# Extending the TensorE diagonal-matmul drive to the first block of batch 1, with the row split between engines rebalanced in blocks 6 to 8

A Trainium2 kernel in raw Bass, reviewed for correctness before it was run.

## The reference

~~~python
import numpy as np
import jax
import jax.numpy as jnp
def _softmax(x, axis=-1):
    return jax.nn.softmax(x, axis=axis)
def _gelu(x):
    return jax.nn.gelu(x, approximate=True)
def _silu(x):
    return jax.nn.silu(x)
def _sigmoid(x):
    return jax.nn.sigmoid(x)
def _layernorm(x, axis=-1, eps=1e-05):
    m = jnp.mean(x, axis=axis, keepdims=True)
    v = jnp.var(x, axis=axis, keepdims=True)
    return (x - m) / jnp.sqrt(v + eps)
def _scatter_add(tgt, idx, src, axis=0):
    return tgt.at[idx].add(src)
def _segment_sum(src, seg, n):
    return jax.ops.segment_sum(src, seg, n)
kernel_name = 'mk_xattn_ffn_d1_seqx_r2_0ca223'
def setup_inputs(seed: int=0):
    np.random.seed(seed)
    _w = jnp.asarray
    def _rec_inputs():
        import jax
        import jax.numpy as jnp
        _rk = jax.random.key(seed)
        x = 4.136e-05 + 0.9999 * jax.random.normal(jax.random.fold_in(_rk, 1), (4, 1024, 1024), jnp.float32)
        _lenS = 1024 - jax.random.randint(jax.random.fold_in(_rk, 7), (4,), 0, max(1, 1024 // 4) + 1, jnp.int32)
        _lenS2 = 1024 - jax.random.randint(jax.random.fold_in(_rk, 8), (4,), 0, max(1, 1024 // 4) + 1, jnp.int32)
        _ctx_1024P = jax.random.normal(jax.random.fold_in(_rk, 11), (4, 16, 512), jnp.float32)
        _ctx_1024c = jax.random.dirichlet(jax.random.fold_in(_rk, 511), 0.3 * jnp.ones((16,), jnp.float32), (4, 1024))
        _ctx_1024t = jnp.einsum('bsk,bkd->bsd', _ctx_1024c, _ctx_1024P)
        _ctx_1024t = _ctx_1024t * jax.lax.rsqrt(jnp.mean(jnp.square(_ctx_1024t)) + 1e-12) * 0.953939
        ctx_1024 = -0.000292821 + 1.00034 * (_ctx_1024t + 0.3 * jax.random.normal(jax.random.fold_in(_rk, 611), (4, 1024, 512), jnp.float32))
        return (x, ctx_1024)
    x, ctx_1024 = _rec_inputs()
    def _L0_xattn_setup():
        import jax, jax.numpy as jnp
        import numpy as np
        import math
        B, L, DM = (2, 1024, 512)
        DS, DC, EXP = (16, 4, 2)
        DI = EXP * DM
        DR = math.ceil(DM / 16)
        DT_MIN, DT_MAX, DT_FLOOR = (0.001, 0.1, 0.0001)
        def _ssm_forward(hidden_states, z, in_proj_w, conv_w, conv_b, x_proj_w, dt_proj_w, dt_proj_b, A_log, D):
            b = hidden_states.shape[0]
            x = jnp.einsum('ed,bld->bel', in_proj_w, hidden_states)
            xp = jnp.pad(x, ((0, 0), (0, 0), (DC - 1, 0)))
            xc = jax.lax.conv_general_dilated(xp, conv_w[:, None, :], window_strides=(1,), padding='VALID', dimension_numbers=('NCH', 'OIH', 'NCH'), feature_group_count=DI)
            u = jax.nn.silu(xc + conv_b[None, :, None])
            x_dbl = jnp.einsum('ke,bel->bkl', x_proj_w, u)
            dt_lo = x_dbl[:, :DR]
            Bm = x_dbl[:, DR:DR + DS]
            Cm = x_dbl[:, DR + DS:]
            delta = jax.nn.softplus(jnp.einsum('er,brl->bel', dt_proj_w, dt_lo) + dt_proj_b[None, :, None])
            A = -jnp.exp(A_log)
            def step(state, xs):
                d_t, B_t, C_t, u_t = xs
                dA = jnp.exp(d_t[..., None] * A)
                state = state * dA + (d_t * u_t)[..., None] * B_t[:, None, :]
                y_t = jnp.einsum('ben,bn->be', state, C_t)
                return (state, y_t)
            xs = (jnp.moveaxis(delta, -1, 0), jnp.moveaxis(Bm, -1, 0), jnp.moveaxis(Cm, -1, 0), jnp.moveaxis(u, -1, 0))
            state0 = jnp.zeros((b, DI, DS), delta.dtype)
            _, ys = jax.lax.scan(step, state0, xs)
            y = jnp.moveaxis(ys, 0, -1)
            y = y + D[None, :, None] * u
            y = y * jax.nn.silu(z)
            return jnp.swapaxes(y, 1, 2)
        key = jax.random.key(seed)
        ks = jax.random.split(key, 8)
        hidden_states = jax.random.normal(ks[0], (B, L, DM), jnp.float32)
        z = jax.random.normal(ks[1], (B, DI, L), jnp.float32)
        in_proj_w = jax.random.normal(ks[2], (DI, DM), jnp.float32) * DM ** (-0.5)
        conv_w = jax.random.normal(ks[3], (DI, DC), jnp.float32) * DC ** (-0.5)
        conv_b = jnp.zeros((DI,), jnp.float32)
        x_proj_w = jax.random.normal(ks[4], (DR + 2 * DS, DI), jnp.float32) * DI ** (-0.5)
        dt_std = DR ** (-0.5)
        dt_proj_w = jax.random.uniform(ks[5], (DI, DR), jnp.float32, -dt_std, dt_std)
        dt = jnp.exp(jax.random.uniform(ks[6], (DI,), jnp.float32) * (math.log(DT_MAX) - math.log(DT_MIN)) + math.log(DT_MIN))
        dt = jnp.clip(dt, DT_FLOOR)
        dt_proj_b = dt + jnp.log(-jnp.expm1(-dt))
        A_log = jnp.log(jnp.broadcast_to(jnp.arange(1, DS + 1, dtype=jnp.float32), (DI, DS)))
        D = jnp.ones((DI,), jnp.float32)
        return dict(hidden_states=hidden_states, z=z, in_proj_w=in_proj_w, conv_w=conv_w, conv_b=conv_b, x_proj_w=x_proj_w, dt_proj_w=dt_proj_w, dt_proj_b=dt_proj_b, A_log=A_log, D=D)
    _L0_xattn_all = _L0_xattn_setup()
    _L0_xattn_in = {k: v for k, v in _L0_xattn_all.items() if k in ('in_proj_w', 'conv_w', 'conv_b', 'x_proj_w', 'dt_proj_w', 'dt_proj_b', 'A_log', 'D')}
    del _L0_xattn_all
    def _L0_ffn_setup():
        import jax, jax.numpy as jnp
        import numpy as np
        B, S, D_IN, D_OUT = (4, 1024, 1024, 1024)
        E, R, TOP_K = (8, 8, 2)
        ALPHA = 16.0
        SCALE = ALPHA / R
        key = jax.random.key(seed)
        ks = jax.random.split(key, 6)
        x = jax.random.normal(ks[0], (B, S, D_IN), dtype=jnp.float32)
        W_base = jax.random.normal(ks[1], (D_OUT, D_IN), dtype=jnp.float32) / np.sqrt(D_IN)
        b_base = jax.random.normal(ks[2], (D_OUT,), dtype=jnp.float32) * 0.01
        W_router = jax.random.normal(ks[3], (E, D_IN), dtype=jnp.float32) / np.sqrt(D_IN)
        A_w = jax.random.normal(ks[4], (E, R, D_IN), dtype=jnp.float32) / np.sqrt(D_IN)
        B_w = jax.random.normal(ks[5], (E, D_OUT, R), dtype=jnp.float32) * 0.02
        return {'x': x, 'W_base': W_base, 'b_base': b_base, 'W_router': W_router, 'A_w': A_w, 'B_w': B_w}
    _L0_ffn_all = _L0_ffn_setup()
    _L0_ffn_in = {k: v for k, v in _L0_ffn_all.items() if k in ('W_base', 'b_base', 'W_router', 'A_w', 'B_w')}
    del _L0_ffn_all
    return {'x': x, 'ctx_1024': ctx_1024, 'L0_xattn_in_proj_w': _L0_xattn_in['in_proj_w'], 'L0_xattn_conv_w': _L0_xattn_in['conv_w'], 'L0_xattn_conv_b': _L0_xattn_in['conv_b'], 'L0_xattn_x_proj_w': _L0_xattn_in['x_proj_w'], 'L0_xattn_dt_proj_w': _L0_xattn_in['dt_proj_w'], 'L0_xattn_dt_proj_b': _L0_xattn_in['dt_proj_b'], 'L0_xattn_A_log': _L0_xattn_in['A_log'], 'L0_xattn_D': _L0_xattn_in['D'], 'L0_ffn_W_base': _L0_ffn_in['W_base'], 'L0_ffn_b_base': _L0_ffn_in['b_base'], 'L0_ffn_W_router': _L0_ffn_in['W_router'], 'L0_ffn_A_w': _L0_ffn_in['A_w'], 'L0_ffn_B_w': _L0_ffn_in['B_w']}
def reference(x, ctx_1024, L0_xattn_in_proj_w, L0_xattn_conv_w, L0_xattn_conv_b, L0_xattn_x_proj_w, L0_xattn_dt_proj_w, L0_xattn_dt_proj_b, L0_xattn_A_log, L0_xattn_D, L0_ffn_W_base, L0_ffn_b_base, L0_ffn_W_router, L0_ffn_A_w, L0_ffn_B_w):
    import jax
    import jax.numpy as jnp
    def _L0_xattn_ref(hidden_states, z, in_proj_w, conv_w, conv_b, x_proj_w, dt_proj_w, dt_proj_b, A_log, D):
        import jax, jax.numpy as jnp
        import numpy as np
        import math
        B, L, DM = (2, 1024, 512)
        DS, DC, EXP = (16, 4, 2)
        DI = EXP * DM
        DR = math.ceil(DM / 16)
        DT_MIN, DT_MAX, DT_FLOOR = (0.001, 0.1, 0.0001)
        def _ssm_forward(hidden_states, z, in_proj_w, conv_w, conv_b, x_proj_w, dt_proj_w, dt_proj_b, A_log, D):
            b = hidden_states.shape[0]
            x = jnp.einsum('ed,bld->bel', in_proj_w, hidden_states)
            xp = jnp.pad(x, ((0, 0), (0, 0), (DC - 1, 0)))
            xc = jax.lax.conv_general_dilated(xp, conv_w[:, None, :], window_strides=(1,), padding='VALID', dimension_numbers=('NCH', 'OIH', 'NCH'), feature_group_count=DI)
            u = jax.nn.silu(xc + conv_b[None, :, None])
            x_dbl = jnp.einsum('ke,bel->bkl', x_proj_w, u)
            dt_lo = x_dbl[:, :DR]
            Bm = x_dbl[:, DR:DR + DS]
            Cm = x_dbl[:, DR + DS:]
            delta = jax.nn.softplus(jnp.einsum('er,brl->bel', dt_proj_w, dt_lo) + dt_proj_b[None, :, None])
            A = -jnp.exp(A_log)
            def step(state, xs):
                d_t, B_t, C_t, u_t = xs
                dA = jnp.exp(d_t[..., None] * A)
                state = state * dA + (d_t * u_t)[..., None] * B_t[:, None, :]
                y_t = jnp.einsum('ben,bn->be', state, C_t)
                return (state, y_t)
            xs = (jnp.moveaxis(delta, -1, 0), jnp.moveaxis(Bm, -1, 0), jnp.moveaxis(Cm, -1, 0), jnp.moveaxis(u, -1, 0))
            state0 = jnp.zeros((b, DI, DS), delta.dtype)
            _, ys = jax.lax.scan(step, state0, xs)
            y = jnp.moveaxis(ys, 0, -1)
            y = y + D[None, :, None] * u
            y = y * jax.nn.silu(z)
            return jnp.swapaxes(y, 1, 2)
        return _ssm_forward(hidden_states, z, in_proj_w, conv_w, conv_b, x_proj_w, dt_proj_w, dt_proj_b, A_log, D)
    def _L0_ffn_ref(x, W_base, b_base, W_router, A_w, B_w):
        import jax, jax.numpy as jnp
        import numpy as np
        B, S, D_IN, D_OUT = (4, 1024, 1024, 1024)
        E, R, TOP_K = (8, 8, 2)
        ALPHA = 16.0
        SCALE = ALPHA / R
        y = jnp.einsum('bsd,od->bso', x, W_base) + b_base
        logits = jnp.einsum('bsd,ed->bse', x, W_router)
        topk_vals, topk_idx = jax.lax.top_k(logits, TOP_K)
        gates = jax.nn.softmax(topk_vals, axis=-1)
        h = jnp.einsum('bsd,erd->bser', x, A_w)
        expert_outs = jnp.einsum('bser,eor->bseo', h, B_w) * SCALE
        topk_outs = jnp.take_along_axis(expert_outs, topk_idx[..., None], axis=2)
        fused = jnp.sum(topk_outs * gates[..., None], axis=2)
        return y + fused
    x = x + _L0_xattn_ref(ctx_1024, _layernorm(x, axis=-1), L0_xattn_in_proj_w, L0_xattn_conv_w, L0_xattn_conv_b, L0_xattn_x_proj_w, L0_xattn_dt_proj_w, L0_xattn_dt_proj_b, L0_xattn_A_log, L0_xattn_D)
    x = x + _L0_ffn_ref(_layernorm(x, axis=-1), L0_ffn_W_base, L0_ffn_b_base, L0_ffn_W_router, L0_ffn_A_w, L0_ffn_B_w)
    return x
_drawn_inputs = setup_inputs
def setup_inputs(seed=0):
    import zlib
    import numpy as np
    out = dict(_drawn_inputs(seed))
    spreads = {'L0_xattn_conv_b': (0.0, 0.1), 'L0_xattn_D': (1.0, 0.2)}
    factors = {'L0_xattn_dt_proj_w': 4.907, 'L0_ffn_b_base': 8.0}
    for name, (base, spread) in spreads.items():
        noise = np.random.default_rng([zlib.crc32(name.encode()), seed]).standard_normal(out[name].shape)
        drawn = base * np.exp(spread * noise) if base else spread * noise
        out[name] = jnp.asarray(drawn.astype(out[name].dtype))
    for name, factor in factors.items():
        out[name] = (out[name] * factor).astype(out[name].dtype)
    return out
~~~

## The kernel before

This version passed the check below.

Parts that the change does not touch are left out, as marked.

~~~python
import concourse.bass as bass
from concourse import mybir
from collections import namedtuple
from contextlib import ExitStack
B, L, DM, DI, DS, DR = 4, 1024, 512, 1024, 16, 32
P = 128
NE = DI // P
NK = DM // P
NC = 4
H = 512
NEX, RANK = 8, 8
NH = NEX * RANK
NT = B * L // P
NBLK = B * NE
SCALE = 16.0 / RANK
EPS = 1e-5
HUGE = 3.4028234663852886e38
FP32, BF16 = mybir.dt.float32, mybir.dt.bfloat16
ALU = mybir.AluOpType
ACT = mybir.ActivationFunctionType
LOGEXP, SILU, SOFT = "natural_log_exp_and_others", "silu_and_others", "softplus"
LATE = 9
FIRST_SPLITS = 6
FIRST_TAIL = NBLK - LATE
RING, DECAYS, STATES, PRODS, DRIVES = 4, 4, 3, 3, 2
DIAGONALS_AT = {(NBLK - NE - 1, 12): (B - 1, 4), (NBLK - NE, 2): (B - 1, 8), (NBLK - NE, 6): (B - 1, 13)}
DECAY_AT = [(n - 2) % DS for n in range(DS)]
DECAY_AT[12] = DECAY_AT[13] = 10
FRONT = [[(0, 0), (0, 1), (1, 0)], [(1, 1), (2, 0), (2, 1)], [(3, 0), (3, 1)], [(4, 0), (4, 1), (5, 0)],
         [(5, 1), (6, 0), (6, 1)], [(7, 0), (7, 1)], [], []]
def front_halves():
    table = []
    for E in range(NBLK):
        b, r = E // NE, E % NE
        table.append([((b + 1) * NE + c, h) for c, h in FRONT[r]] if b + 1 < B else [])
    return table
HALVES = front_halves()
HALF_INDEX = {u: i for i, u in enumerate(u for row in HALVES for u in row)}
SPREAD_OUT = (((2, 3, 4, 4), (5, 6, 7, 8), (9, 10, 11, 12)), (6, 10, 14), (6, 10, 15))
IN_ONE_GO = (((5,), (8,), (12,)), (7, 10, 14), (7, 10, 15))
IN_TWOS = (((3, 3, 5, 5), (6, 6, 8, 8), (10, 10, 11, 11)), (6, 9, 13), (7, 10, 14))
def front_plan(E):
    if ON_PE[E] and len(HALVES[E]):
        return IN_TWOS
    return SPREAD_OUT if E < LATE and E % NE < NE - 1 else IN_ONE_GO
def gate_at(E):
    if E % NE == NE - 1 and E // NE + 1 < B:
        return (5, 6) if E // NE + 1 in DIAGONALS else (4, 5)
    return ((3, 4) if E < NE else (4, 5)) if ON_PE[E] else (2, 3)
def sizes_at(E):
    if E % NE == NE - 1 and E // NE + 1 < B:
        return (7, 8) if E // NE + 1 in DIAGONALS else (6, 7)
    return ((1, 2) if E < NE else (2, 3)) if ON_PE[E] else (0, 1)
COMPLETE = [[U for U, h in (HALVES[E - 1][2:] if E else []) + HALVES[E][:2] if h == 1] for E in range(NBLK)]
B_ROWS = (1, 3, 6, 8, 11, 14)
DIAGONALS = {0: (3, 5, 8, 10, 13), B - 1: (4, 8, 13)}
ON_PE = [DIAGONALS.get(E // NE, ()) if E else () for E in range(NBLK)]
POOL_ROWS = {0: (1, 6, 11, 14), B - 1: (1, 6, 11, 14)}
ON_POOL = [(1, 6, 14) if E == NE - 1 else POOL_ROWS[E // NE] if ON_PE[E] else tuple(n for n in B_ROWS if n != 8 or len(HALVES[E]) > 1) for E in range(NBLK)]
P_STEPS = [(E, n) for E in range(NBLK) for n in ON_POOL[E]]
K_STEPS = [(E, n) for E in range(NBLK) for n in ON_PE[E]]
R_STEPS = [(E, n) for E in range(NBLK) for n in range(DS) if n not in ON_POOL[E]]
D_STEPS = [s for s in R_STEPS if s not in K_STEPS]
FIRST_PIECE = 2
PIECES = [range(len(DIAGONALS[0]) * 4 * i // (DS - FIRST_PIECE), len(DIAGONALS[0]) * 4 * (i + 1) // (DS - FIRST_PIECE))
          for i in range(DS - FIRST_PIECE)]
P_INDEX = {s: i for i, s in enumerate(P_STEPS)}
K_INDEX = {s: i for i, s in enumerate(K_STEPS)}
R_INDEX = {s: i for i, s in enumerate(R_STEPS)}
D_INDEX = {s: i for i, s in enumerate(D_STEPS)}
P_BEFORE = [sum(len(ON_POOL[e]) for e in range(E)) for E in range(NBLK + 1)]
K_BEFORE = [sum(len(ON_PE[e]) for e in range(E)) for E in range(NBLK + 1)]
R_BEFORE = [DS * E - P_BEFORE[E] for E in range(NBLK + 1)]
D_BEFORE = [R_BEFORE[E] - K_BEFORE[E] for E in range(NBLK + 1)]
T_BEFORE = [sum(bool(ON_PE[e]) for e in range(E)) for E in range(NBLK + 1)]
SPREAD = tuple(n for n in range(DS) if any(s[1] == n for s in D_STEPS))
Places = namedtuple("Places", "turned routed gates masks sums xnT")
def after(engine, semaphore, count):
    if count <= 0:
        return
    engine.wait_ge(semaphore, count)
def half(h):
    return slice(h * H, (h + 1) * H)
def program(nc, t_in, out):
    u_d, yy_d = (nc.dram_tensor(name, (B, DI, L), FP32, kind="Internal").ap() for name in ("u_d", "yy_d"))
    bc_d = nc.dram_tensor("bc_d", (B, 2 * DS, L), FP32, kind="Internal").ap()
    x_rows, u_rows, yy_tiles, out_tiles = (
        dram.rearrange("b (k p) l -> (b k) p l", p=P) for dram in (t_in["x"], u_d, yy_d, out))
    with ExitStack() as stack:
        def sb(name, shape, dt=FP32):
            return stack.enter_context(nc.sbuf_tensor(name, shape, dt))
        def sem(name):
            return stack.enter_context(nc.semaphore(name))
# ... lines 94 to 97 left out
        ctx = sb("ctx", [P, NK, L])
        conv = sb("conv", [P, 2, L])
        xd = sb("xd", [P, L])
        parts = sb("parts", [96, 2, L], BF16)
# ... lines 102 to 104 left out
        bT = sb("bT", [P, NE, 2 * DS])
        sel = sb("sel", [96, len(SPREAD), P], BF16)
        c_rows = sb("c_rows", [P, RING, L])
        b_rows = sb("b_rows", [P, len(B_ROWS), L])
# ... lines 109 to 130 left out
        row = [stack.enter_context(nc.psum_tensor(f"row{i}", [P, L], FP32)) for i in range(2)]
        y_ps = stack.enter_context(nc.psum_tensor("y_ps", [P, L], FP32))
        bank_a = stack.enter_context(nc.psum_tensor("bank_a", [P, H], FP32))
        bank_b = stack.enter_context(nc.psum_tensor("bank_b", [P, H], FP32))
        NHX = NH + NEX
# ... lines 136 to 147 left out
        c_in = [sem(f"c_in{i}") for i in range(RING)]
        b_in = [sem(f"b_in{i}") for i in range(len(B_ROWS))]
        u_out = [sem(f"u_out{i}") for i in range(2)]
        res_out = [sem(f"res_out{h}") for h in range(2)]
# ... lines 152 to 161 left out
        first_split = sem("first_split")
        b_turned, bT_ready, diagonal_ready, du_turned, duT_ready = (sem(n) for n in (
            "b_turned", "bT_ready", "diagonal_ready", "du_turned", "duT_ready"))
        dt_ready, v_copied, delta_ready, du_ready = (sem(n) for n in ("dt_ready", "v_copied", "delta_ready", "du_ready"))
        gsum_ready, gmean_ready, gsq_ready, glnvar_ready, grstd_ready, gbias_ready, sz_ready, gate_turned, gate_copied = (
            sem(n) for n in ("gsum_ready", "gmean_ready", "gsq_ready", "glnvar_ready", "grstd_ready", "gbias_ready",
                             "sz_ready", "gate_turned", "gate_copied"))
        a_step, skip_ready, skip_used, b_ready, pool_drive, dve_drive, decay_ready, scan_done, prod_ready, summed, yy_ready = (
            sem(n) for n in ("a_step", "skip_ready", "skip_used", "b_ready", "pool_drive", "dve_drive", "decay_ready",
                             "scan_done", "prod_ready", "summed", "yy_ready"))
        x1_tail = sem("x1_tail")
# ... lines 173 to 177 left out
                             "egap_ready", "esum_ready"))
        gate1_ready, mask_ready, gm_ready, g_ready, g_turned, gT_ready, o_ready, res_ready = (
            sem(n) for n in ("gate1_ready", "mask_ready", "gm_ready", "g_ready", "g_turned", "gT_ready", "o_ready", "res_ready"))
        def scan_of(step):
            return step[0] * DS + step[1] + 1
        def x1_place(j):
            if j <= FIRST_TAIL:
                return x1[:, j % 2, :]
            return ctx[:, j - FIRST_TAIL - 1, :] if j <= FIRST_TAIL + NK else c_rows[:, j - FIRST_TAIL - 1 - NK, :]
        def yy_place(j):
            k = j - FIRST_TAIL - 1
            return b_rows[:, k, :] if k < len(B_ROWS) else drive_rows[:, k - len(B_ROWS), :]
        def front_bank(E, i):
            return bank_a if front_plan(E) is not IN_ONE_GO and i != 1 else bank_b
        def diagonal(b, n):
            if b == 0:
                return w_o[:, DIAGONALS[0].index(n), :]
            return (b_rows[:, 1, :], b_rows[:, 3, :], conv[:, 0, :])[DIAGONALS[b].index(n)]
        def duT(E):
            return w_o[:, len(DIAGONALS[0]), :] if E < NE else conv[:, 1, :]
        def du_bank(E, h):
            return bank_a if E < NE and h == 1 else bank_b
        def diagonals_before(b, n):
            return (DIAGONALS[b].index(n) + 1 if n is not None else 0) + (len(DIAGONALS[0]) if b else 0)
        block = stack.enter_context(nc.Block())
        @block.sync
        def _(sp):
            def load_ctx(b, k):
                if b == 1:
                    sp.wait_ge(x0_ready, NE)
                elif b > 1:
                    sp.wait_ge(us_used, (b - 1) * 2 * NE)
                sp.dma_start(ctx[:, k, :], t_in["ctx"][b, :, k, :]).then_inc(ctx_in[k], 16)
            def load_w_in(U):
                if U >= 2:
                    if U - 2 < NE:
                        sp.wait_ge(x0_ready, U - 1)
                    else:
                        sp.wait_ge(x_ready, HALF_INDEX[U - 2, 1] + 1)
# ... lines 217 to 220 left out
            def store_u(U):
                sp.wait_ge(u_ready, U + 1)
                sp.dma_start(u_rows[U], decay[:, U % DECAYS, :] if U < NE else conv[:, U % 2, :]).then_inc(u_out[U % 2], 16)
            def load_us(b, s):
                if s == 0:
# ... lines 226 to 232 left out
                sp.wait_ge(u_out[E % 2], 16 * (E // 2 + 1))
                after(sp, skip_used, E)
                sp.dma_start(skip[:, :], u_rows[E]).then_inc(u_again_in, 16)
            def store_bc(b):
                sp.wait_ge(xd_copied, 2 * b + 2)
                sp.dma_start(bc_d[b], xd[0:2 * DS, :]).then_inc(bc_out, 16)
            def load_c(q):
                if q >= NBLK * DS:
                    return
                b, n = q // (NE * DS), q % DS
                sp.wait_ge(bc_out, 16 * (b + 1))
                after(sp, prod_ready, q - RING + 1)
                sp.dma_start(c_rows[:, q % RING, :], bc_d[b, DS + n:DS + n + 1, :].to_broadcast([P, L])).then_inc(c_in[q % RING], 16)
            def load_b(b, i):
                sp.wait_ge(bc_out, 16 * (b + 1))
                if (b * NE, B_ROWS[i]) not in P_INDEX:
                    return
                last = max([0] + [P_INDEX[s] + 1 for s in P_STEPS if s[0] < b * NE and s[1] == B_ROWS[i]])
                after(sp, pool_drive, last)
                sp.dma_start(b_rows[:, i, :], bc_d[b, B_ROWS[i]:B_ROWS[i] + 1, :].to_broadcast([P, L])).then_inc(b_in[i], 16)
            def store_yy(E):
                b, e = E // NE, E % NE
                sp.wait_ge(yy_ready, E + 1)
                sp.dma_start(yy_d[b, :, e * P:(e + 1) * P].rearrange("(k p) c -> p k c", p=P),
                             yy[:, :].rearrange("p (k c) -> p k c", c=P)).then_inc(yy_out, 16)
            def load_x(j):
                if j <= FIRST_TAIL:
                    after(sp, x1_ready, 16 * j)
                    for h in range(2):
                        after(sp, res_out[h], 16 * (j - 1))
                elif j <= FIRST_TAIL + NK:
# ... lines 264 to 297 left out
            for i in range(1, RING - 1):
                load_c(i)
            for i in range(2, len(B_ROWS)):
                load_b(0, i)
            def section(E, m):
                b, r, j = E // NE, E % NE, E - LATE
                load_c(E * DS + m + RING - 1)
                last = r == NE - 1 and b + 1 < B
                if last:
                    if m == 4:
                        store_bc(b + 1)
                    for i, n in enumerate(B_ROWS):
                        if m == max(n + 1, 6 + i):
                            load_b(b + 1, i)
                if E == 1 and m == 0:
                    sp.dma_start(w_ra[:, :, :], t_in["w_ra"]).then_inc(dense_in, 16)
                if E == NE and m in range(DS - NE, DS):
                    if m == DS - NE:
                        sp.wait_ge(b_ready, R_INDEX[K_STEPS[K_BEFORE[NE] - 1]] + 1)
                    sp.dma_start(w_o[:, m - (DS - NE), :], t_in["w_o"][:, m - (DS - NE), :]).then_inc(dense_in, 16)
                if m == 2 and j >= 1:
                    store_half(j - 1, 1)
                if m == 3:
                    if E:
                        store_yy(E - 1)
                    if j >= -1:
                        load_x(j + 1)
                if m == (5 if gate_at(E) != (2, 3) else 4) and E + 1 < NBLK:
                    load_xrow(E + 1)
                if m == 7 and E + 1 < NBLK:
                    load_u_again(E + 1)
                for i, at in enumerate((7, 10, 14)):
                    if m == at and len(HALVES[E]) > i and HALVES[E][i][1] == 1 and HALVES[E][i][0] + 2 < NBLK:
                        load_w_in(HALVES[E][i][0] + 2)
                if m == 13:
                    for U in COMPLETE[E]:
# ... lines 334 to 366 left out
        def _(pe):
            freed = [None]
            freed_a = [None]
            def take_bank_a():
                if freed_a[0] is not None:
                    pe.wait_ge(*freed_a[0])
            def take_bank_b():
                if freed[0] is not None:
                    pe.wait_ge(*freed[0])
            def project(E, i, ks):
                U, h = HALVES[E][i]
# ... lines 378 to 390 left out
                if NK - 1 in ks:
                    last.then_inc(x_ready, 1)
                    (freed_a if bank is bank_a else freed)[0] = conv_done, HALF_INDEX[U, h] + 1
            def dt_half(E, h):
                take_bank_b()
                pe.wait_ge(xd_copied, 2 * (E // NE) + h + 1)
                nc.tensor.matmul(bank_b[:, :], w_bdt[96:96 + DR, E % NE * P:(E % NE + 1) * P], xd[96:96 + DR, half(h)],
                                 start=True, stop=True).then_inc(dt_ready, 1)
                freed[0] = v_copied, 2 * E + h - 1
            def turn_gate(E, h):
                take_bank_b()
                if h == 0:
                    pe.wait_ge(sz_ready, E + 1)
                for c in range(NE // 2):
                    last = nc.tensor.transpose(bank_b[:, c * P:(c + 1) * P], xrow[:, h * H + c * P:h * H + (c + 1) * P], ident[:, :])
                last.then_inc(gate_turned, 1)
                freed[0] = gate_copied, 2 * E + h + 1
            def reduce_u(b, h, cs):
                if 0 in cs:
                    take_bank_b()
                for c in cs:
                    pe.wait_ge(us_in[c], 16 * (2 * (b - 1) + h + 1))
                    last = nc.tensor.matmul(bank_b[:, :], w_x[:, c, :], ctx[:, c // 2, half(c % 2)], start=(c == 0), stop=(c == NE - 1))
                    last.then_inc(us_used, 1)
                if NE - 1 in cs:
                    freed[0] = xd_copied, 2 * b + h + 1
            def spread(E, n):
                q = E * DS + n
                if E == 0 and n == 0:
                    pe.wait_ge(first_split, FIRST_SPLITS)
                elif n == 0 and E % NE == 0:
                    pe.wait_ge(split_done, E // NE)
                after(pe, scan_done, q - 1)
                for h in range(2):
                    last = nc.tensor.matmul(row[n % 2][:, half(h)], sel[:, SPREAD.index(n), :], parts[:, E // NE % 2, half(h)], start=True, stop=True)
                last.then_inc(b_ready, 1)
            def turn_b(b, bank):
                if b == 0:
                    take_bank_a()
                else:
                    take_bank_b()
                pe.wait_ge(xd_copied, 2 * b + 2)
                for c in range(NE):
                    last = nc.tensor.transpose(bank[:, c * 2 * DS:(c + 1) * 2 * DS], xd[0:2 * DS, c * P:(c + 1) * P], ident[0:2 * DS, 0:2 * DS])
                last.then_inc(b_turned, 1)
                (freed_a if b == 0 else freed)[0] = bT_ready, 1 if b == 0 else 2
            def turn_du(E, h):
                bank = du_bank(E, h)
                if bank is bank_a:
                    take_bank_a()
                else:
                    take_bank_b()
                if h == 0:
                    pe.wait_ge(du_ready, E + 1)
                for c in range(NE // 2):
                    last = nc.tensor.transpose(bank[:, c * P:(c + 1) * P], du[:, E % 2, h * H + c * P:h * H + (c + 1) * P], ident[:, :])
                last.then_inc(du_turned, 1)
                (freed_a if bank is bank_a else freed)[0] = duT_ready, 2 * T_BEFORE[E] + h + 1
            def times_b(E, n):
                b, q = E // NE, E * DS + n
                pe.wait_ge(diagonal_ready, diagonals_before(b, n))
                pe.wait_ge(duT_ready, 2 * T_BEFORE[E] + 2)
                pe.wait_ge(scan_done, q - 1)
                for c in range(NE):
                    at = slice(c * P, (c + 1) * P)
                    last = nc.tensor.matmul(row[n % 2][:, at], duT(E)[:, at], diagonal(b, n)[:, at], start=True, stop=True)
                last.then_inc(b_ready, 1)
            def turn_into_y(source, first, last_one):
                for i in range(NE):
                    last = nc.tensor.matmul(y_ps[:, i * P:(i + 1) * P], source[:, i * P:(i + 1) * P], ident[:, :],
                                            start=(first and i % (H // P) == 0), stop=last_one, is_transpose=True, skip_group_check=True)
                return last
            def add_skip(E):
                pe.wait_ge(skip_ready, E + 1)
# ... lines 465 to 471 left out
            def turn(j, i, at, single):
                if i == 0:
                    pe.wait_ge(xn_ready, j + 1)
                if not single:
                    pe.wait_ge(xnT_ready, 2 * j - 1 + i)
                elif i == 0:
# ... lines 478 to 564 left out
            def section(E, m):
# ... lines 566 to 574 left out
                if last and m < 4:
                    reduce_u(b + 1, 1, range(2 * m, 2 * m + 2))
                if last and b + 1 in DIAGONALS and m == 4:
                    turn_b(b + 1, bank_b)
                if m in gate_at(E):
                    turn_gate(E, gate_at(E).index(m))
                if m in sizes_at(E) and E + 1 < NBLK:
                    dt_half(E + 1, sizes_at(E).index(m))
                if dense and m in (2, 3):
                    turn(j, m - 2, beside, True)
# ... lines 585 to 588 left out
                for i, at in enumerate(front_plan(E)[0]):
                    if m in at and len(HALVES[E]) > i and m < 9:
                        project(E, i, [k for k in range(NK) if at[k % len(at)] == m])
                if r == NE - 2 and b + 1 < B and 5 <= m <= 8:
                    if ON_PE[E]:
                        cs = {6: range(3), 7: range(3, 5), 8: range(5, NE)}.get(m, ())
                    else:
                        cs = range(2 * (m - 5), 2 * (m - 5) + 2)
                    reduce_u(b + 1, 0, cs)
                if dense:
                    at = (6, 8, 9, 10) if ON_PE[E] else (6, 7, 9, 10)
                    if m in at:
                        k = 2 * at.index(m)
                        product(j, 0, [k, k + 1], beside, True)
                    if m == 11:
# ... lines 604 to 606 left out
                for i, at in enumerate(front_plan(E)[0]):
                    if m in at and len(HALVES[E]) > i and m >= 9:
                        project(E, i, [k for k in range(NK) if at[k % len(at)] == m])
                if dense:
                    if m >= 13:
                        product(j, 1, range(2 * (m - 13), NE if m == 15 else 2 * (m - 13) + 2), beside, True)
                    if m == 15:
                        experts(j, 1, beside)
                if q >= 2 and m != 2:
                    if m == 3:
                        add_up(q - 3)
                    add_up(q - 2)
                if m == 6:
                    add_skip(E)
                if m == 15 and E + 1 < NBLK and ON_PE[E + 1]:
                    turn_du(E + 1, 0)
                    if E + 1 < NE:
                        turn_du(E + 1, 1)
                if m == 0 and E >= NE and ON_PE[E]:
                    turn_du(E, 1)
            for E in range(NBLK):
                for m in range(DS):
                    section(E, m)
            add_up(NBLK * DS - 2)
            add_up(NBLK * DS - 1)
            pe.wait_ge(scan_done, NBLK * DS)
            for i in range(2):
                turn(FIRST_TAIL, i, alone_at(FIRST_TAIL), False)
            route(FIRST_TAIL, alone_at(FIRST_TAIL))
            for j in range(FIRST_TAIL, NT):
                here, then, more = alone_at(j), alone_at(j + 1), j + 1 < NT
                product(j, 0, range(NE), here, False)
                turn_gates(j, here, False)
                product(j, 1, range(3), here, False)
# ... lines 641 to 650 left out
        def _(act):
# ... lines 652 to 678 left out
            def take_gate(E, h):
                act.wait_ge(gate_turned, 2 * E + h + 1)
                after(act, yy_ready, E)
                nc.scalar.activation(gate[:, half(h)], bank_b[:, :], ACT.Copy).then_inc(gate_copied, 1)
            def take_v(E, h):
                act.wait_ge(dt_ready, 2 * E + h + 1)
# ... lines 685 to 696 left out
            def begin_conv(E, i):
# ... lines 698 to 700 left out
                if h == 0:
                    if U >= NE + 2:
                        act.wait_ge(u_out[U % 2], 16 * (U // 2))
                    nc.scalar.activation(conv[:, U % 2, H:H + NC - 1], bias.to_broadcast([P, NC - 1]), ACT.Copy)
                act.wait_ge(x_ready, HALF_INDEX[U, h] + 1)
                new = slice(0, H) if h == 0 else slice(H + NC - 1, L)
                last = nc.scalar.activation(conv[:, U % 2, new], front_bank(E, i)[:, (NC - 1) * h:], ACT.Identity, bias=bias, scale=tap)
                if h == 0:
                    last.then_inc(conv_begun, 1)
                else:
                    act.wait_ge(conv_done, HALF_INDEX[U, 0] + 1)
                    for t in range(NC - 1):
                        column = conv[:, U % 2, H + t:H + t + 1]
                        last = nc.scalar.activation(column, front_bank(E, i)[:, t:t + 1], ACT.Identity, bias=column, scale=tap)
                    last.then_inc(conv_begun, 1)
            def finish_u(U):
                if U >= NE:
                    act.wait_ge(conv_done, HALF_INDEX[U, 1] + 1)
                    u = conv[:, U % 2, :]
                else:
                    act.wait_ge(first_done, U + 1)
                    u = decay[:, U % DECAYS, :]
                nc.scalar.activation(u, u, ACT.Silu).then_inc(u_ready, 1)
            def take_xd(b, h):
# ... lines 725 to 729 left out
                else:
# ... lines 731 to 733 left out
                    after(act, split_rest2, b - 1)
                source = y_ps[:, half(h)] if b == 0 else bank_b[:, :]
                nc.scalar.activation(xd[:, half(h)], source, ACT.Copy).then_inc(xd_copied, 1)
            def split_first(b):
                act.wait_ge(xd_copied, 2 * b + 2)
                after(act, b_ready, R_BEFORE[(b - 1) * NE])
                nc.scalar.activation(parts[:, b % 2, :], xd[0:96, :], ACT.Copy).then_inc(split_high, 1)
            def split_second(b):
                act.wait_ge(split_rest, b)
                for p in (32, 64):
                    last = nc.scalar.activation(parts[p:p + 32, b % 2, :], xd[p:p + 32, :], ACT.Copy)
                last.then_inc(split_mid, 1)
            def split_third(b):
                act.wait_ge(split_rest2, b)
                nc.scalar.activation(parts[64:96, b % 2, :], xd[64:96, :], ACT.Copy).then_inc(split_done, 1)
            def take_bT(b, bank):
                act.wait_ge(b_turned, 1 if b == 0 else 2)
                if b:
                    act.wait_ge(diagonal_ready, len(DIAGONALS[0]))
                nc.scalar.activation(bT[:, :, :], bank[:, 0:NE * 2 * DS], ACT.Copy).then_inc(bT_ready, 1)
            def make_diagonal(b, n, cs):
                act.wait_ge(bT_ready, 1 if b == 0 else 2)
                if b and 0 in cs:
                    act.wait_ge(u_out[0], 16 * NBLK // 2)
                    act.wait_ge(pool_drive, P_BEFORE[b * NE])
                for c in cs:
                    last = nc.scalar.activation(diagonal(b, n)[:, c * P:(c + 1) * P], ident[:, :], ACT.Copy, scale=bT[:, c, n:n + 1])
                if NE - 1 in cs:
                    last.then_inc(diagonal_ready, 1)
            def take_du(E, h):
                act.wait_ge(du_turned, 2 * T_BEFORE[E] + h + 1)
                if T_BEFORE[E]:
                    act.wait_ge(b_ready, R_INDEX[K_STEPS[K_BEFORE[E] - 1]] + 1)
                if E == (B - 1) * NE:
                    act.wait_ge(u_out[1], 16 * NBLK // 2)
                nc.scalar.activation(duT(E)[:, half(h)], du_bank(E, h)[:, :], ACT.Copy).then_inc(duT_ready, 1)
            def make_decay(E, n):
                q = E * DS + n
                if n == 0:
                    act.wait_ge(delta_ready, E + 1)
                if (E, n) in P_INDEX:
                    after(act, scan_done, q - 1)
                    to = row[n % 2]
                else:
                    i = R_INDEX[E, n]
                    if i >= DECAYS:
                        act.wait_ge(scan_done, scan_of(R_STEPS[i - DECAYS]))
# ... lines 781 to 881 left out
            def section(E, m):
                b, r, j = E // NE, E % NE, E - LATE
                dense = j >= 0
                for i, at in enumerate(front_plan(E)[1]):
                    if m == at and len(HALVES[E]) > i:
                        begin_conv(E, i)
                if (E, m + 1) in P_INDEX:
                    make_decay(E, m + 1)
                for n in range(DS):
                    step = (E if n >= 2 else E + 1, n)
                    if DECAY_AT[n] == m and step in R_INDEX:
                        make_decay(*step)
                if m == 0:
                    scale_skip(E)
                if m == 0 and ON_PE[E]:
                    take_du(E, 0)
                if m == (0 if E < NE else 1) and ON_PE[E]:
                    take_du(E, 1)
                if dense and m == 7:
                    exp_gap(j)
                last = r == NE - 1 and b + 1 < B
                if not last and m - 1 in sizes_at(E) and E + 1 < NBLK:
                    take_v(E + 1, sizes_at(E).index(m - 1))
                if last and m == 4:
                    take_xd(b + 1, 1)
                    split_first(b + 1)
                if last and b + 1 in DIAGONALS and m == 5:
                    take_bT(b + 1, bank_b)
                if E == 0 and m == 1:
                    take_bT(0, bank_a)
                if dense and m in (3, 4):
                    take_turned(j, m - 3, beside, True)
                if m - 1 in gate_at(E):
                    take_gate(E, gate_at(E).index(m - 1))
                if last and m - 1 in sizes_at(E):
                    take_v(E + 1, sizes_at(E).index(m - 1))
                if last and m == 7:
                    split_second(b + 1)
# ... lines 920 to 939 left out
                if dense and m == 11:
                    take_gates(j, beside)
                if (E, m) in DIAGONALS_AT:
                    make_diagonal(*DIAGONALS_AT[E, m], range(NE))
                if E == 0 and m >= FIRST_PIECE:
                    for k in PIECES[m - FIRST_PIECE]:
# ... lines 946 to 979 left out
        def _(dve):
# ... lines 981 to 1012 left out
            def drive(E, n):
                if n == 0:
                    dve.wait_ge(du_ready, E + 1)
                dve.wait_ge(b_ready, R_INDEX[E, n] + 1)
                nc.vector.tensor_tensor(row[n % 2][:, :], du[:, E % 2, :], row[n % 2][:, :], ALU.mult).then_inc(dve_drive, 1)
            def scan(E, n):
# ... lines 1019 to 1023 left out
                else:
                    i = R_INDEX[E, n]
                    if (E, n) in K_INDEX:
                        dve.wait_ge(b_ready, i + 1)
                    else:
                        dve.wait_ge(dve_drive, D_INDEX[E, n] + 1)
# ... lines 1030 to 1087 left out
            def section(E, m):
# ... lines 1089 to 1101 left out
                if dense and m == 10:
                    if r == NE - 2 and b + 1 < B:
                        dve.wait_ge(xd_copied, 2 * (b + 1) + 1)
                    elif len(HALVES[E]) > 1:
                        dve.wait_ge(conv_done, HALF_INDEX[HALVES[E][1]] + 1)
                    elif r == NE - 1 and b + 1 < B:
                        dve.wait_ge(v_copied, 2 * (E + 1))
# ... lines 1109 to 1132 left out
        def _(pool):
            def make_du(E):
                pool.wait_ge(delta_ready, E + 1)
                pool.wait_ge(u_again_in, 16 * (E + 1))
                after(pool, dve_drive, D_BEFORE[max(E - 1, 0)])
                after(pool, du_turned, 2 * T_BEFORE[max(E - 1, 0)])
                nc.gpsimd.tensor_tensor(du[:, E % 2, :], delta[:, E % 2, :], skip[:, :], ALU.mult).then_inc(du_ready, 1)
            def drive(E, n):
                i, k = P_INDEX[E, n], B_ROWS.index(n)
                if n == B_ROWS[0]:
                    pool.wait_ge(du_ready, E + 1)
                pool.wait_ge(b_in[k], 16 * (E // NE + 1))
                if i >= DRIVES:
                    pool.wait_ge(scan_done, scan_of(P_STEPS[i - DRIVES]))
                nc.gpsimd.tensor_tensor(drive_rows[:, i % DRIVES, :], du[:, E % 2, :], b_rows[:, k, :], ALU.mult).then_inc(pool_drive, 1)
            def product(q):
                pool.wait_ge(c_in[q % RING], 16 * (q // RING + 1))
                pool.wait_ge(scan_done, q + 1)
                after(pool, summed, q - PRODS + 1)
                nc.gpsimd.tensor_tensor(prod[:, q % PRODS, :], state[:, q % STATES, :], c_rows[:, q % RING, :], ALU.mult).then_inc(prod_ready, 1)
            def add_x(j, h):
                if h == 0:
                    pool.wait_ge(x_tail[j - FIRST_TAIL - 1], 16)
                    pool.wait_ge(yy_tail[j - FIRST_TAIL - 1], 16)
                x = x1_place(j)[:, half(h)]
                nc.gpsimd.tensor_tensor(x, x, yy_place(j)[:, half(h)], ALU.add).then_inc(x1_tail, 1)
            def add_yy(j, stored):
                pool.wait_ge(x_in, 16 * (j + 1))
                pool.wait_ge(yy_out, 16 * stored)
                nc.gpsimd.dma_start(x1_place(j), yy_tiles[j], accum_op=ALU.add).then_inc(x1_ready, 16)
            def split_rest_of(b, first):
                if first:
                    pool.wait_ge(split_high, b)
                    pool.wait_ge(bc_out, 16 * (b + 1))
                    if b in DIAGONALS:
                        pool.wait_ge(b_turned, 2)
                else:
                    pool.wait_ge(split_mid, b)
                nc.gpsimd.tensor_tensor(xd[0:96, :], xd[0:96, :], parts[:, b % 2, :], ALU.subtract).then_inc(split_rest if first else split_rest2, 1)
            make_du(0)
            drive(0, B_ROWS[0])
            def section(E, m):
                b, r, j = E // NE, E % NE, E - LATE
                step = (E + (m + 2) // DS, (m + 2) % DS)
                if step in P_INDEX:
                    drive(*step)
                product(E * DS + m)
                if j >= -1 and m == 6:
                    add_yy(j + 1, E if r == 0 else E - 1)
                if r == NE - 1 and b + 1 < B and m in (6, 8):
                    split_rest_of(b + 1, m == 6)
# ... lines 1184 to 1191 left out
def kernel(**inputs):
# ... lines 1193 to 1197 left out
    bc = w_x[DR:]
    pick = np.zeros((96, len(SPREAD), P), np.float32)
    for k, n in enumerate(SPREAD):
        pick[n::32, k, :] = 1.0
    def by_partition(columns):
        return columns.reshape(NE, P, -1).transpose(1, 0, 2)
    w_bdt = np.zeros((P, DI), np.float32)
    w_bdt[0:NH] = i["L0_ffn_B_w"].transpose(0, 2, 1).reshape(NH, DI)
# ... lines 1206 to 1223 left out
    for name, a in arrays.items():
        arrays[name] = a = np.ascontiguousarray(a)
        t[name] = nc.dram_tensor(f"in_{name}", a.shape, mybir.dt.from_np(a.dtype), kind="ExternalInput").ap()
    out = nc.dram_tensor("out", (B, L, DI), FP32, kind="ExternalOutput").ap()
# ... lines 1228 to 1231 left out
~~~

## The change

In batches 0 and 3 some scan drives are already formed on TensorE, by multiplying a transposed `du` with a diagonal matrix of one B row. The change does the same for rows 3, 5 and 8 of block 8, the first block of batch 1. It reuses the batch 0 slots of `w_o` before the real `w_o` weights are loaded. In the last two blocks of batch 0 it thins out the TensorE and GpSimd rows, so that ScalarE has time to build the new diagonals and the old slots fall free early. The waits become general counts over the batches that have diagonals.

~~~diff
--- before.py
+++ after.py
@@ -22,9 +22,10 @@
 LATE = 9
 FIRST_SPLITS = 6
 FIRST_TAIL = NBLK - LATE
 RING, DECAYS, STATES, PRODS, DRIVES = 4, 4, 3, 3, 2
-DIAGONALS_AT = {(NBLK - NE - 1, 12): (B - 1, 4), (NBLK - NE, 2): (B - 1, 8), (NBLK - NE, 6): (B - 1, 13)}
+DIAGONALS_AT = {(NE - 1, 12): (1, 3), (NE - 1, 14): (1, 5), (NE, 3): (1, 8),
+                (NBLK - NE - 1, 12): (B - 1, 4), (NBLK - NE, 2): (B - 1, 8), (NBLK - NE, 6): (B - 1, 13)}
 DECAY_AT = [(n - 2) % DS for n in range(DS)]
 DECAY_AT[12] = DECAY_AT[13] = 10
 FRONT = [[(0, 0), (0, 1), (1, 0)], [(1, 1), (2, 0), (2, 1)], [(3, 0), (3, 1)], [(4, 0), (4, 1), (5, 0)],
          [(5, 1), (6, 0), (6, 1)], [(7, 0), (7, 1)], [], []]
@@ -45,19 +46,20 @@
     return SPREAD_OUT if E < LATE and E % NE < NE - 1 else IN_ONE_GO
 def gate_at(E):
     if E % NE == NE - 1 and E // NE + 1 < B:
         return (5, 6) if E // NE + 1 in DIAGONALS else (4, 5)
-    return ((3, 4) if E < NE else (4, 5)) if ON_PE[E] else (2, 3)
+    return ((3, 4) if E <= NE else (4, 5)) if ON_PE[E] else (2, 3)
 def sizes_at(E):
     if E % NE == NE - 1 and E // NE + 1 < B:
         return (7, 8) if E // NE + 1 in DIAGONALS else (6, 7)
-    return ((1, 2) if E < NE else (2, 3)) if ON_PE[E] else (0, 1)
+    return ((1, 2) if E <= NE else (2, 3)) if ON_PE[E] else (0, 1)
 COMPLETE = [[U for U, h in (HALVES[E - 1][2:] if E else []) + HALVES[E][:2] if h == 1] for E in range(NBLK)]
 B_ROWS = (1, 3, 6, 8, 11, 14)
-DIAGONALS = {0: (3, 5, 8, 10, 13), B - 1: (4, 8, 13)}
-ON_PE = [DIAGONALS.get(E // NE, ()) if E else () for E in range(NBLK)]
-POOL_ROWS = {0: (1, 6, 11, 14), B - 1: (1, 6, 11, 14)}
-ON_POOL = [(1, 6, 14) if E == NE - 1 else POOL_ROWS[E // NE] if ON_PE[E] else tuple(n for n in B_ROWS if n != 8 or len(HALVES[E]) > 1) for E in range(NBLK)]
+DIAGONALS = {0: (3, 5, 8, 10, 13), 1: (3, 5, 8), B - 1: (4, 8, 13)}
+FEWER = {**{E: () for E in range(NE + 1, 2 * NE)}, 0: (), NE - 2: (3, 5, 13), NE - 1: (5, 8, 10, 13)}
+ON_PE = [FEWER.get(E, DIAGONALS.get(E // NE, ())) for E in range(NBLK)]
+POOL_ROWS = {0: (1, 6, 11, 14), 1: (1, 6, 11, 14), B - 1: (1, 6, 11, 14)}
+ON_POOL = [(1, 14) if E == NE - 1 else (1, 6, 14) if E == NE - 2 else POOL_ROWS[E // NE] if ON_PE[E] else tuple(n for n in B_ROWS if n != 8 or len(HALVES[E]) > 1) for E in range(NBLK)]
 P_STEPS = [(E, n) for E in range(NBLK) for n in ON_POOL[E]]
 K_STEPS = [(E, n) for E in range(NBLK) for n in ON_PE[E]]
 R_STEPS = [(E, n) for E in range(NBLK) for n in range(DS) if n not in ON_POOL[E]]
 D_STEPS = [s for s in R_STEPS if s not in K_STEPS]
@@ -189,17 +191,19 @@
             return b_rows[:, k, :] if k < len(B_ROWS) else drive_rows[:, k - len(B_ROWS), :]
         def front_bank(E, i):
             return bank_a if front_plan(E) is not IN_ONE_GO and i != 1 else bank_b
         def diagonal(b, n):
-            if b == 0:
-                return w_o[:, DIAGONALS[0].index(n), :]
+            if b < B - 1:
+                return w_o[:, DIAGONALS[b].index(n), :]
             return (b_rows[:, 1, :], b_rows[:, 3, :], conv[:, 0, :])[DIAGONALS[b].index(n)]
         def duT(E):
-            return w_o[:, len(DIAGONALS[0]), :] if E < NE else conv[:, 1, :]
+            return w_o[:, len(DIAGONALS[0]), :] if E <= NE else conv[:, 1, :]
         def du_bank(E, h):
-            return bank_a if E < NE and h == 1 else bank_b
+            return bank_a if E <= NE and h == 1 else bank_b
         def diagonals_before(b, n):
-            return (DIAGONALS[b].index(n) + 1 if n is not None else 0) + (len(DIAGONALS[0]) if b else 0)
+            return DIAGONALS[b].index(n) + 1 + sum(len(DIAGONALS[e]) for e in DIAGONALS if e < b)
+        def batches_turned(b):
+            return sum(e <= b for e in DIAGONALS)
         block = stack.enter_context(nc.Block())
         @block.sync
         def _(sp):
             def load_ctx(b, k):
@@ -244,9 +248,9 @@
                 after(sp, prod_ready, q - RING + 1)
                 sp.dma_start(c_rows[:, q % RING, :], bc_d[b, DS + n:DS + n + 1, :].to_broadcast([P, L])).then_inc(c_in[q % RING], 16)
             def load_b(b, i):
                 sp.wait_ge(bc_out, 16 * (b + 1))
-                if (b * NE, B_ROWS[i]) not in P_INDEX:
+                if not any((E, B_ROWS[i]) in P_INDEX for E in range(b * NE, b * NE + NE)):
                     return
                 last = max([0] + [P_INDEX[s] + 1 for s in P_STEPS if s[0] < b * NE and s[1] == B_ROWS[i]])
                 after(sp, pool_drive, last)
                 sp.dma_start(b_rows[:, i, :], bc_d[b, B_ROWS[i]:B_ROWS[i] + 1, :].to_broadcast([P, L])).then_inc(b_in[i], 16)
@@ -312,9 +316,9 @@
                 if E == 1 and m == 0:
                     sp.dma_start(w_ra[:, :, :], t_in["w_ra"]).then_inc(dense_in, 16)
                 if E == NE and m in range(DS - NE, DS):
                     if m == DS - NE:
-                        sp.wait_ge(b_ready, R_INDEX[K_STEPS[K_BEFORE[NE] - 1]] + 1)
+                        sp.wait_ge(b_ready, R_INDEX[K_STEPS[K_BEFORE[NE + 1] - 1]] + 1)
                     sp.dma_start(w_o[:, m - (DS - NE), :], t_in["w_o"][:, m - (DS - NE), :]).then_inc(dense_in, 16)
                 if m == 2 and j >= 1:
                     store_half(j - 1, 1)
                 if m == 3:
@@ -432,9 +436,9 @@
                 pe.wait_ge(xd_copied, 2 * b + 2)
                 for c in range(NE):
                     last = nc.tensor.transpose(bank[:, c * 2 * DS:(c + 1) * 2 * DS], xd[0:2 * DS, c * P:(c + 1) * P], ident[0:2 * DS, 0:2 * DS])
                 last.then_inc(b_turned, 1)
-                (freed_a if b == 0 else freed)[0] = bT_ready, 1 if b == 0 else 2
+                (freed_a if b == 0 else freed)[0] = bT_ready, batches_turned(b)
             def turn_du(E, h):
                 bank = du_bank(E, h)
                 if bank is bank_a:
                     take_bank_a()
@@ -619,11 +623,11 @@
                 if m == 6:
                     add_skip(E)
                 if m == 15 and E + 1 < NBLK and ON_PE[E + 1]:
                     turn_du(E + 1, 0)
-                    if E + 1 < NE:
+                    if E + 1 <= NE:
                         turn_du(E + 1, 1)
-                if m == 0 and E >= NE and ON_PE[E]:
+                if m == 0 and E > NE and ON_PE[E]:
                     turn_du(E, 1)
             for E in range(NBLK):
                 for m in range(DS):
                     section(E, m)
@@ -746,15 +750,17 @@
             def split_third(b):
                 act.wait_ge(split_rest2, b)
                 nc.scalar.activation(parts[64:96, b % 2, :], xd[64:96, :], ACT.Copy).then_inc(split_done, 1)
             def take_bT(b, bank):
-                act.wait_ge(b_turned, 1 if b == 0 else 2)
+                act.wait_ge(b_turned, batches_turned(b))
                 if b:
-                    act.wait_ge(diagonal_ready, len(DIAGONALS[0]))
+                    act.wait_ge(diagonal_ready, diagonals_before(b, DIAGONALS[b][0]) - 1)
                 nc.scalar.activation(bT[:, :, :], bank[:, 0:NE * 2 * DS], ACT.Copy).then_inc(bT_ready, 1)
             def make_diagonal(b, n, cs):
-                act.wait_ge(bT_ready, 1 if b == 0 else 2)
-                if b and 0 in cs:
+                act.wait_ge(bT_ready, batches_turned(b))
+                if b == 1 and 0 in cs:
+                    act.wait_ge(b_ready, R_INDEX[NE - 1, 8] + 1)
+                if b == B - 1 and 0 in cs:
                     act.wait_ge(u_out[0], 16 * NBLK // 2)
                     act.wait_ge(pool_drive, P_BEFORE[b * NE])
                 for c in cs:
                     last = nc.scalar.activation(diagonal(b, n)[:, c * P:(c + 1) * P], ident[:, :], ACT.Copy, scale=bT[:, c, n:n + 1])
@@ -894,9 +900,9 @@
                 if m == 0:
                     scale_skip(E)
                 if m == 0 and ON_PE[E]:
                     take_du(E, 0)
-                if m == (0 if E < NE else 1) and ON_PE[E]:
+                if m == (0 if E <= NE else 1) and ON_PE[E]:
                     take_du(E, 1)
                 if dense and m == 7:
                     exp_gap(j)
                 last = r == NE - 1 and b + 1 < B
@@ -1164,9 +1170,9 @@
                 if first:
                     pool.wait_ge(split_high, b)
                     pool.wait_ge(bc_out, 16 * (b + 1))
                     if b in DIAGONALS:
-                        pool.wait_ge(b_turned, 2)
+                        pool.wait_ge(b_turned, batches_turned(b))
                 else:
                     pool.wait_ge(split_mid, b)
                 nc.gpsimd.tensor_tensor(xd[0:96, :], xd[0:96, :], parts[:, b % 2, :], ALU.subtract).then_inc(split_rest if first else split_rest2, 1)
             make_du(0)
~~~

## The check

The check is the build for the chip, then a run in the instruction-level simulator with its race detector on. The run must end, and the outputs must be finite and agree with the reference within bounds. The ways it can end:

A. it passes
B. a data race: two accesses to the same memory (SBUF, PSUM or DRAM) that nothing orders, a PSUM bank conflict among them
C. a semaphore race: a wait that different increments can meet, or an increment or clear that is not ordered with a wait and can change what the wait sees
D. deadlock or hang: instructions wait on each other for ever, whether the build finds the cycle, the simulator stops, or the run times out
E. NaN or inf turns up in an output or on the way
F. wrong values: finite, but they differ from the reference by more than the check allows
G. a read of memory that was never written or still holds another tile's data, or an access out of bounds
H. the build refuses the kernel: no space, an operand or instruction that the hardware rules do not allow, or a check of the builder such as low-precision accumulation
I. the chip stops the program with an error

## The review, before the run

**Resulting tables.** `ON_PE` is (3,5,8,10,13) for blocks 1–5, (3,5,13) for 6, (5,8,10,13) for 7, (3,5,8) for 8, empty for 9–23 and (4,8,13) for 24–31. `ON_POOL` is (1,6,14) for 6, (1,14) for 7 and (1,6,11,14) for 8.

**Diagonal slots in `w_o`.** Batch 1 takes slots 0, 1 and 2.
- Their last batch 0 readers are (6,3), (7,5) and (7,8).
- `act.wait_ge(b_ready, R_INDEX[NE - 1, 8] + 1)` follows all three, because TensorE issues steps in order. (7,8) is in `R_STEPS`, so the lookup is valid.
- (1,3) and (1,5) are made at (7,12) and (7,14), and (1,8) at (8,3), each before its use in block 8.

**`duT` in slot 5.** `take_du(8)` waits for `K_STEPS[K_BEFORE[8] - 1]`, which is (7,13), the last reader. The weight DMA at `E == NE` now waits for `K_STEPS[K_BEFORE[NE + 1] - 1]`, which is (8,8). That is the last reader of both the diagonals and `duT`. SP reaches this wait with C rows loaded through (8,11), so (8,8) does not depend on a later SP instruction.

**Counts.**
- `b_turned` and `bT_ready` reach 1, 2 and 3 for batches 0, 1 and 3, which matches `batches_turned`.
- `diagonal_ready` is 5 after batch 0. `times_b` waits for 6, 7, 8 in batch 1 and for 9, 10, 11 in batch 3. `take_bT` waits for 5 and then 8.
- `T_BEFORE[8]` is 7, so block 8 waits for `duT_ready` 16. `T_BEFORE[24]` is 8.

**B rows.** (8,3) and (8,8) have left `P_INDEX`, but blocks 9 and later still use both rows. The `any(...)` in `load_b` keeps those loads, so `b_in[k]` still reaches `16 * (E // NE + 1)`. Batch 3 still skips rows 3 and 8, whose buffers hold diagonals.

**`xd` and `bT`.** `turn_b(1, bank_b)` reads `xd` after `xd_copied` 4. GpSimd overwrites `xd` only after `b_turned` 2, because `b in DIAGONALS` now holds for 1. The next `take_xd` follows `split_rest2`.

**Banks in block 7.** `bank_b` passes through `reduce_u` (0–3), `turn_b` (4), `turn_gate` (5, 6) and `dt_half` (7, 8). ScalarE empties it at 4, 5, 6, 7, 8 and 9. Block 23 already uses this order. `load_xrow(8)` at SP section 5 waits for a TensorE instruction of section 6, whose chain needs nothing later from SP.

**Banks in block 8.** `turn_du(8,0)` uses `bank_b` and `turn_du(8,1)` uses `bank_a`, both at (7,15). `take_du` takes both at (8,0). Then `dt_half` runs at 1 and 2, the gate at 3 and 4, and the projections under `IN_TWOS`. This is the layout of block 1. The tests in `du_bank`, `duT`, the TensorE section and the ScalarE section all changed together to `<= NE` or `> NE`.

**Decay ring.** Row 11 becomes an R step in block 6, so decay 13, made at section 10, waits for scan (6,9). Block 7 already had that dependency. Row 6 in block 7 makes decay 6 wait for scan (7,2), which is harmless.

**Numerics.** The product is the fp32 `du` times B through a diagonal, as in batch 0. `bT` is filled before the residual subtraction alters `xd`.

**Least trust.** Step (7,6) becomes a D step, so `SPREAD` now contains 6 and has 14 entries. `sel` grows by 256 bytes per partition. SBUF is evidently tight, since `w_o`, `conv` and `b_rows` are all borrowed as scratch, and the allocations left out prevent an exact sum. The contents are right: `pick[n::32, k, :]` and `SPREAD.index(n)` follow the new tuple. A second small risk is a call of `diagonals_before` with `None` in omitted code. The visible calls all pass a row.

Chances: A 79%, B 4%, C 1%, D 5%, E 1%, F 3%, G 1%, H 5%, I 1%.

Forecast: A

## The result

The version passed the check. It also gave the right result on a Trainium2 chip.

## An earlier try

An earlier version of this change deadlocked:

~~~text
DeadlockException: Deadlock detected!
simulate(): machine quiescent with 36 timeline(s) still parked — deadlock:
  core 0 I-12625: parked on SemWait { wait: SyncWait { sync_type: semaphore, id: 205, ant_name: Some("scan_done"), wait_mode: sem_ge_imm, wait_value: Some(149), wait_reg: None }, receive_overhead_ns: 8 }
  core 0 I-12627: parked on DeviceAcquire { device: Engine { engine: Activation, component: WAIT_STAGE }, role: OTHER, parts: DeviceParts { mask: 65535, mode: 0 } }
  core 0 I-12629: parked on DeviceAcquire { device: Engine { engine: Activation, component: WAIT_STAGE }, role: OTHER, parts: DeviceParts { mask: 65535, mode: 0 } }
  core 0 I-12631: parked on DeviceAcquire { device: Engine { engine: Activation, component: WAIT_STAGE }, role: OTHER, parts: DeviceParts { mask: 65535, mode: 0 } }
  core 0 I-12633: parked on DeviceAcquire { device: Engine { engine: Activation, component: WAIT_STAGE }, role: OTHER, parts: DeviceParts { mask: 65535, mode: 0 } }
  core 0 I-12634: parked on DeviceAcquire { device: Engine { engine: Activation, component: WAIT_STAGE }, role: OTHER, parts: DeviceParts { mask: 65535, mode: 0 } }
[cut]
~~~

From that version to this one:

~~~diff
--- before.py
+++ after.py
@@ -243,19 +243,19 @@
             def load_c(q):
                 if q >= NBLK * DS:
                     return
                 b, n = q // (NE * DS), q % DS
                 sp.wait_ge(bc_out, 16 * (b + 1))
                 after(sp, prod_ready, q - RING + 1)
                 sp.dma_start(c_rows[:, q % RING, :], bc_d[b, DS + n:DS + n + 1, :].to_broadcast([P, L])).then_inc(c_in[q % RING], 16)
             def load_b(b, i):
                 sp.wait_ge(bc_out, 16 * (b + 1))
-                if (b * NE, B_ROWS[i]) not in P_INDEX:
+                if not any((E, B_ROWS[i]) in P_INDEX for E in range(b * NE, b * NE + NE)):
                     return
                 last = max([0] + [P_INDEX[s] + 1 for s in P_STEPS if s[0] < b * NE and s[1] == B_ROWS[i]])
                 after(sp, pool_drive, last)
                 sp.dma_start(b_rows[:, i, :], bc_d[b, B_ROWS[i]:B_ROWS[i] + 1, :].to_broadcast([P, L])).then_inc(b_in[i], 16)
             def store_yy(E):
                 b, e = E // NE, E % NE
                 sp.wait_ge(yy_ready, E + 1)
                 sp.dma_start(yy_d[b, :, e * P:(e + 1) * P].rearrange("(k p) c -> p k c", p=P),
                              yy[:, :].rearrange("p (k c) -> p k c", c=P)).then_inc(yy_out, 16)
~~~

## Which parts matter

Each of these was run through the same check:

- the change without its part at lines 316 to 436 (from `sp.wait_ge(b_ready, R_INDEX[K_STEPS[K_BEFORE[NE] - 1]] + 1)`) of the kernel before: failed with a data race ("PsumBankConflict: PSUM bank conflict (core 0): PE WRITE(bank_b) and the earlier Activation READ(bank_b) both use PSUM bank 7, partitions 0-31, and nothing orders them: the earlier instruction is Activation instruction #1164 and engine PE is only synchronized with Activation instructions through #1161. Two engines may not access one 2048-byte PSUM bank within the same 32-partition quadrant at the same time, reads included and whether or not their bytes overlap (here partitions 0-127 on Activation and 0-127 on PE): the bank is one single-ported RAM per par")
- the change without its part at lines 623 to 756 (from `if E + 1 < NE:`) of the kernel before: deadlocked ("DeadlockException: Deadlock detected! / simulate(): machine quiescent with 25 timeline(s) still parked — deadlock: /   core 0 I-12456: parked on SemWait { wait: SyncWait { sync_type: semaphore, id: 131, ant_name: Some("u_out0"), wait_mode: sem_ge_imm, wait_value: Some(256), wait_reg: None }, receive_overhead_ns: 4 }")
- the change without its part at lines 898 to 1168 (from `if m == (0 if E < NE else 1) and ON_PE[E]:`) of the kernel before: passed the check

## Why

The version holds because the waits and tests that were tied to "batch 0, then the last batch" now allow for a third batch with diagonals. One earlier try and three runs with a part left out show which lines carry this.

**B rows.** Rows 3 and 8 are on TensorE in block 8, so `(8, 3)` and `(8, 8)` are not in `P_INDEX`. Blocks 9 to 15, the rest of batch 1, still drive row 3 on GpSimd. The earlier try kept `if (b * NE, B_ROWS[i]) not in P_INDEX:`, and that line is its only difference from this version.
- In code order, SP calls `load_b(1, 1)` in section (7,7), which there returns without a DMA. GpSimd calls `drive(9, 3)` later, in its section (9,1), and waits for `b_in[1]` to reach 32. Only batch 0 has raised it, to 16. The next increment in SP's code is `load_b(2, 1)` in section (15,7). SP does not get there, since `load_c` waits for GpSimd's products.
- Scan (9,3) would be count 148. The tool shows `scan_done` awaited at 149. `make_decay(9, 6)` asks for exactly that, since q is 150. GpSimd's own wait is not among the lines shown.
- `any(...)` restores the load, and still skips rows 3 and 8 in batch 3, whose buffers hold diagonals.

**`bank_b` after `turn_b`.** `turn_b` leaves `bT_ready, batches_turned(b)` for the next user of the bank. The old value 2 is right for batch 1 and stale for batch 3, where `bT_ready` is already 2. `turn_gate(23, 0)` could then write while `take_bT` reads. The run without lines 316 to 436 reported this kind of conflict: PE WRITE against Activation READ of `bank_b`.

**Building batch 1's diagonals.** Slots 0 to 2 of `w_o` were last read by (6,3), (7,5) and (7,8). `act.wait_ge(b_ready, R_INDEX[NE - 1, 8] + 1)` follows all three. With the old test `if b and 0 in cs`, `make_diagonal(1, 3)` at ScalarE section (7,12) waits for `u_out[0]` at 256. That count needs `store_u(30)`, which needs `finish_u(30)`. This comes later in ScalarE's own code, as U = 30 is projected in block 20. ScalarE would wait for itself. The run without lines 623 to 756 deadlocked on `u_out0` at 256.

**Lines that proved slack.** The run without lines 898 to 1168 passed.
- `take_du(8, 1)` may come one section later.
- The `b_turned` count 2 instead of 3 did no harm in batch 3. By count, GpSimd's `product` at (23,6) waits for `summed` at 372, which TensorE reaches in section (23,5), after `turn_b` in (23,4). This assumes that each `add_up`, whose body is left out, raises `summed` once.

**`w_o` weights.** The new wait covers (8,8), the last reader of the borrowed slots. It may also be slack. `load_c` in SP section (8,8) already waits for product (8,7), and in section (8,10), where slot 2 is loaded, for product (8,9). Restoring the old wait alone was not run.

**Not settled.** The new `turn_du` tests were removed only together with the lines that deadlocked. The `w_o` slot wait (`R_INDEX[NE - 1, 8]`) was not removed alone either. The tables were never varied. The pass shows that the larger `sel` fits.

## On a chip

A pass in the simulator cannot by itself show that every order holds on the chip; this version was run on a Trainium2 chip and gave the right result, as the result states. The variant without lines 898 to 1168 is shown in the simulator only; by the count above its slack leans on TensorE completing matmuls in program order, which the Trainium skill's page on TensorE states.

## The review in hindsight

The review was right. The deciding step was its paragraph on B rows. It saw that (8,3) and (8,8) leave `P_INDEX` while later blocks of batch 1 still use the rows, and that `any(...)` keeps `b_in[k]` at the awaited count. The earlier try failed on exactly that line. Counting `b_turned` and `bT_ready` as 1, 2 and 3 was another sound step: the run with the old 2 as the release of `bank_b`, and the old `w_o` wait, failed on that bank.

Two places were thinner. For block 7 it leaned on "Block 23 already uses this order". The order is indeed old, but block 23 is where the old release value goes stale, and the line `(freed_a if b == 0 else freed)[0]` was not quoted. For `xd` it credited "GpSimd overwrites `xd` only after `b_turned` 2" and looked at batch 1 only. The run without lines 898 to 1168 shows that batch 3's value there is not what keeps the order.

Its least trusted place, the space for a larger `sel`, was closed by the pass. The count of 14 entries follows from the tables.

## What to carry to other kernels

When a scheme that served a first and a last batch gains one in between, find every literal count and every test such as `1 if b == 0 else 2` or `if b`, and evaluate it for all batches. The stale value can bite in the batch that did not change, as it did for `bank_b`. When one block leaves a table, check each loader that looks only at that block to decide for the whole batch: a skipped load can leave a semaphore short and hang the kernel, as it did here.
